# A change to a kernel

A Trainium2 kernel in raw Bass. Each change is traced through the code before it is run; then its result is given, and at the end why.

## The reference

~~~python
import numpy as np
import jax
import jax.numpy as jnp
def _softmax(x, axis=-1):
    return jax.nn.softmax(x, axis=axis)
def _gelu(x):
    return jax.nn.gelu(x, approximate=True)
def _silu(x):
    return jax.nn.silu(x)
def _sigmoid(x):
    return jax.nn.sigmoid(x)
def _layernorm(x, axis=-1, eps=1e-05):
    m = jnp.mean(x, axis=axis, keepdims=True)
    v = jnp.var(x, axis=axis, keepdims=True)
    return (x - m) / jnp.sqrt(v + eps)
def _scatter_add(tgt, idx, src, axis=0):
    return tgt.at[idx].add(src)
def _segment_sum(src, seg, n):
    return jax.ops.segment_sum(src, seg, n)
kernel_name = 'mk_early_fusion_d1_tok_img768_r4_cf69c9'
def setup_inputs(seed: int=0):
    np.random.seed(seed)
    _w = jnp.asarray
    def _rec_inputs():
        import jax
        import jax.numpy as jnp
        _rk = jax.random.key(seed)
        x = -0.000356955 + 1 * jax.random.normal(jax.random.fold_in(_rk, 1), (128, 3, 224, 224), jnp.float32)
        txt = -0.000642543 + 1.41352 * jax.random.normal(jax.random.fold_in(_rk, 2), (128, 77, 192), jnp.float32)
        return (x, txt)
    x, txt = _rec_inputs()
    def _L0_tok_setup():
        import jax, jax.numpy as jnp
        import numpy as np
        P = 16
        IMG = 224
        C = 3
        HID = 192
        NP = (IMG // P) ** 2
        PATCH_DIM = C * P * P
        def _extract_patches(images):
            B, c, H, Wd = images.shape
            x = images.reshape(B, c, H // P, P, Wd // P, P)
            x = x.transpose(0, 2, 4, 1, 3, 5)
            return x.reshape(B, H // P * (Wd // P), c * P * P)
        key = jax.random.key(seed)
        k1, k2, k3, k4 = jax.random.split(key, 4)
        images = jax.random.normal(k1, (128, C, IMG, IMG), dtype=jnp.float32)
        W = jax.random.normal(k2, (HID, PATCH_DIM), dtype=jnp.float32) * PATCH_DIM ** (-0.5)
        b = jax.random.normal(k3, (HID,), dtype=jnp.float32) * 0.01
        pos = jax.random.normal(k4, (1, NP, HID), dtype=jnp.float32)
        return {'images': images, 'W': W, 'b': b, 'pos': pos}
    _L0_tok_all = _L0_tok_setup()
    _L0_tok_in = {k: v for k, v in _L0_tok_all.items() if k in ('W', 'b', 'pos')}
    del _L0_tok_all
    def _L0_attn_setup():
        import jax, jax.numpy as jnp
        import numpy as np
        import math
        EMBED_DIM = 192
        NUM_HEADS = 12
        N_QUBITS = 96
        D_K = N_QUBITS // NUM_HEADS
        key = jax.random.key(seed)
        k1, k2, k3 = jax.random.split(key, 3)
        x = jax.random.normal(k1, (8, 256, EMBED_DIM), dtype=jnp.float32)
        theta = jax.random.uniform(k2, (N_QUBITS,), dtype=jnp.float32, minval=-math.pi, maxval=math.pi)
        W_combine = jax.random.normal(k3, (EMBED_DIM, N_QUBITS), dtype=jnp.float32) / math.sqrt(N_QUBITS)
        return {'x': x, 'theta': theta, 'W_combine': W_combine}
    _L0_attn_all = _L0_attn_setup()
    _L0_attn_in = {k: v for k, v in _L0_attn_all.items() if k in ('theta', 'W_combine')}
    del _L0_attn_all
    def _L0_ffn_setup():
        import jax, jax.numpy as jnp
        import numpy as np
        DIM = 192
        HIDDEN = 192
        NUM_EXPERTS = 4
        B, S = (16, 512)
        key = jax.random.key(seed)
        ks = jax.random.split(key, 7)
        sd = 1.0 / np.sqrt(DIM)
        sh = 1.0 / np.sqrt(HIDDEN)
        return {'x': jax.random.normal(ks[0], (B, S, DIM), dtype=jnp.float32), 'router_w': jax.random.uniform(ks[1], (DIM, NUM_EXPERTS), jnp.float32, -sd, sd), 'router_b': jax.random.uniform(ks[2], (NUM_EXPERTS,), jnp.float32, -sd, sd), 'w1': jax.random.uniform(ks[3], (NUM_EXPERTS, DIM, HIDDEN), jnp.float32, -sd, sd), 'b1': jax.random.uniform(ks[4], (NUM_EXPERTS, HIDDEN), jnp.float32, -sd, sd), 'w2': jax.random.uniform(ks[5], (NUM_EXPERTS, HIDDEN, DIM), jnp.float32, -sd, sd), 'b2': jax.random.uniform(ks[6], (NUM_EXPERTS, DIM), jnp.float32, -sd, sd)}
    _L0_ffn_all = _L0_ffn_setup()
    _L0_ffn_in = {k: v for k, v in _L0_ffn_all.items() if k in ('router_w', 'router_b', 'w1', 'b1', 'w2', 'b2')}
    del _L0_ffn_all
    return {'x': x, 'txt': txt, 'L0_tok_W': _L0_tok_in['W'], 'L0_tok_b': _L0_tok_in['b'], 'L0_tok_pos': _L0_tok_in['pos'], 'L0_attn_theta': _L0_attn_in['theta'], 'L0_attn_W_combine': _L0_attn_in['W_combine'], 'L0_ffn_router_w': _L0_ffn_in['router_w'], 'L0_ffn_router_b': _L0_ffn_in['router_b'], 'L0_ffn_w1': _L0_ffn_in['w1'], 'L0_ffn_b1': _L0_ffn_in['b1'], 'L0_ffn_w2': _L0_ffn_in['w2'], 'L0_ffn_b2': _L0_ffn_in['b2']}
def reference(x, txt, L0_tok_W, L0_tok_b, L0_tok_pos, L0_attn_theta, L0_attn_W_combine, L0_ffn_router_w, L0_ffn_router_b, L0_ffn_w1, L0_ffn_b1, L0_ffn_w2, L0_ffn_b2):
    import jax
    import jax.numpy as jnp
    def _L0_tok_ref(images, W, b, pos):
        import jax, jax.numpy as jnp
        import numpy as np
        P = 16
        IMG = 224
        C = 3
        HID = 192
        NP = (IMG // P) ** 2
        PATCH_DIM = C * P * P
        def _extract_patches(images):
            B, c, H, Wd = images.shape
            x = images.reshape(B, c, H // P, P, Wd // P, P)
            x = x.transpose(0, 2, 4, 1, 3, 5)
            return x.reshape(B, H // P * (Wd // P), c * P * P)
        patches = _extract_patches(images)
        emb = jnp.einsum('bnd,hd->bnh', patches, W) + b
        return emb + pos
    def _L0_attn_ref(x, theta, W_combine):
        import jax, jax.numpy as jnp
        import numpy as np
        import math
        EMBED_DIM = 192
        NUM_HEADS = 12
        N_QUBITS = 96
        D_K = N_QUBITS // NUM_HEADS
        B, S, _ = x.shape
        xs = x[..., :N_QUBITS]
        q_vecs = jnp.cos(xs) * jnp.cos(theta)
        q = q_vecs.reshape(B, S, NUM_HEADS, D_K).transpose(0, 2, 1, 3)
        scores = jnp.einsum('bhsd,bhtd->bhst', q, q) / math.sqrt(D_K)
        probs = jax.nn.softmax(scores, axis=-1)
        attn = jnp.einsum('bhst,bhtd->bhsd', probs, q)
        attn = attn.transpose(0, 2, 1, 3).reshape(B, S, N_QUBITS)
        return attn @ W_combine.T
    def _L0_ffn_ref(x, router_w, router_b, w1, b1, w2, b2):
        import jax, jax.numpy as jnp
        import numpy as np
        DIM = 192
        HIDDEN = 192
        NUM_EXPERTS = 4
        B, S = (16, 512)
        logits = jnp.einsum('bsd,de->bse', x, router_w) + router_b
        probs = jax.nn.softmax(logits, axis=-1)
        idx = jnp.argmax(probs, axis=-1)
        dispatch = jax.nn.one_hot(idx, NUM_EXPERTS, dtype=x.dtype)
        h = jnp.einsum('bsd,edh->besh', x, w1) + b1[None, :, None, :]
        h = jax.nn.gelu(h, approximate=False)
        y = jnp.einsum('besh,ehd->besd', h, w2) + b2[None, :, None, :]
        out = jnp.einsum('besd,bse->bsd', y, dispatch)
        out = out + x
        return out
    h = _L0_tok_ref(x, L0_tok_W, L0_tok_b, L0_tok_pos)
    h = jnp.concatenate([h, txt], axis=1)
    h = h + _L0_attn_ref(_layernorm(h, axis=-1), L0_attn_theta, L0_attn_W_combine)
    h = h + _L0_ffn_ref(_layernorm(h, axis=-1), L0_ffn_router_w, L0_ffn_router_b, L0_ffn_w1, L0_ffn_b1, L0_ffn_w2, L0_ffn_b2)
    return h
_drawn_inputs = setup_inputs
def setup_inputs(seed=0):
    import zlib
    import numpy as np
    out = dict(_drawn_inputs(seed))
    spreads = {}
    factors = {'L0_tok_b': 8.0, 'L0_ffn_b1': 8.0, 'L0_ffn_b2': 3.285}
    for name, (base, spread) in spreads.items():
        noise = np.random.default_rng([zlib.crc32(name.encode()), seed]).standard_normal(out[name].shape)
        drawn = base * np.exp(spread * noise) if base else spread * noise
        out[name] = jnp.asarray(drawn.astype(out[name].dtype))
    for name, factor in factors.items():
        out[name] = (out[name] * factor).astype(out[name].dtype)
    return out
~~~

## The kernel

This version passes the check below. Parts that the changes do not touch are left out, as marked.

~~~python
import numpy as np
import concourse.bass as bass
from concourse import mybir
from contextlib import ExitStack
f32 = mybir.dt.float32
f16 = mybir.dt.float16
ALU = mybir.AluOpType
ACT = mybir.ActivationFunctionType
AX = mybir.AxisListType
B = 128
SLOTS = 2
PAIRS = B // SLOTS
D = 192
TI, TX = 196, 77
T = TI + TX
TS, NT = 98, 3
TP = TS * NT
PD = 768
KP = PD // 128
NQ, NH, DK = 96, 12, 8
NG, HG = 3, 4
KC = 128
KR = T - 2 * KC
TK = 288
NE = 4
HC = NE * D // 128
# ... lines 27 to 31 left out
class At:
    def __init__(self, base, reg=None):
        self.base, self.reg = base, reg
    def n(self, per, c=0):
        v = per * self.base + c
        return v if self.reg is None else self.reg * per + v
    @property
    def first(self):
        return self.reg is None and self.base == 0
    @property
    def last(self):
        return self.reg is None and self.base == PAIRS - 1
    def next(self):
        return At(self.base + 1, self.reg)
    def prev(self):
        return At(self.base - 1, self.reg)
# ... lines 48 to 55 stand in the diff
        self.reg, self.start = reg, self.count
# ... lines 57 to 145 stand in the diff
            if name in mine:
                mine[name](i, *where)
    follow(first_steps())
    follow(pair_steps(At(0), False, True))
    turns = PAIRS - 2
    with eng.Fori(0, turns) as j:
        for t in tallies:
            t.enter(j)
        follow(pair_steps(At(1, j), True, True))
    for t in tallies:
        t.leave(turns)
    follow(pair_steps(At(PAIRS - 1), True, False))
    follow(last_steps())
def early_fusion_kernel(nc, patches, txt, w_patch, b_patch, pos, theta, w_combine, w_router,
                        b_router, w1, b1, w2, b2, out):
    ctx = ExitStack()
    with ctx:
        def sb(name, shape, dt=f32):
            return ctx.enter_context(nc.sbuf_tensor(name, shape, dt))
        def sem(name):
            return ctx.enter_context(nc.semaphore(name))
        w_patch_sb = sb("w_patch_sb", [128, KP, D])
        pos_sb = sb("pos_sb", [TS, 2, D])
        b_patch_sb = sb("b_patch_sb", [TS, D])
        cos_theta = sb("cos_theta", [TS, NQ])
        w_combine_sb = sb("w_combine_sb", [NQ, D])
# ... lines 172 to 174 left out
        w2_sb = sb("w2_sb", [128, HC, D])
        b2_sb = sb("b2_sb", [100, D])
        ident = sb("ident", [128, 128])
# ... lines 178 to 182 left out
        zero = sb("zero", [TS, 1])
        spare = sb("spare", [1, 1])
        x_sb = sb("x_sb", [128, SLOTS, KP, TI])
# ... lines 186 to 197 left out
        qa_T = sb("qa_T", [128, SLOTS, NG, TK], f16)
        qb_T = sb("qb_T", [128, SLOTS, NG, TK], f16)
        qa_rest = sb("qa_rest", [128, SLOTS, NG, 128], f16)
        q_T = sb("q_T", [NQ, SLOTS, 2 * KC + HG * 32])
# ... lines 202 to 207 left out
        attn = sb("attn", [TS, SLOTS, NT, NQ])
        attn_T = sb("attn_T", [NQ, TP])
        h1 = sb("h1", [TS, SLOTS, NT, D])
# ... lines 211 to 213 left out
        x2 = sb("x2", [TS, SLOTS, NT, D])
        resid = sb("resid", [TS, SLOTS, NT, D])
        x2_T = sb("x2_T", [100, 2, SLOTS, TP])
        logit = sb("logit", [TS, NT, NE])
        top = sb("top", [TS, NT])
        ranked = sb("ranked", [TS, NT, NE])
        best = sb("best", [TS, NT])
        onehot = sb("onehot", [TS, NT, 100])
        hidden = sb("hidden", [128, HC, SLOTS, TP])
# ... lines 223 to 231 stand in the diff
        consts_ready = sem("consts_ready")
# ... lines 233 to 255 stand in the diff
        @block.sync
        def _(sp):
            for dst, src in ((w_patch_sb[:], w_patch), (pos_sb[:], pos),
                             (b_patch_sb[:], b_patch.partition_broadcast(TS)),
                             (normed[:, 0, :], theta.partition_broadcast(TS)),
                             (w_combine_sb[:], w_combine), (w_router_sb[:], w_router),
                             (b_router_sb[:], b_router.partition_broadcast(TS)),
                             (w1_sb[0:96, 0, :], w1[0]), (w1_sb[0:96, 1, :], w1[1]),
                             (w2_sb[:], w2), (b2_sb[96:100, :], b2)):
                sp.dma_start(dst, src).then_inc(consts_loaded, 16)
            def load(i, s):
                b = i.n(SLOTS, s)
                if not i.first:
# ... lines 269 to 279 stand in the diff
            sp.wait_ge(consts_made, N_MADE)
            for e in range(NE):
                sp.dma_start(w1_sb[96 + e:97 + e, 1, e * D:(e + 1) * D], b1[e:e + 1, :]).then_inc(consts_loaded, 16)
            for s in range(SLOTS):
                load(At(0), s)
# ... lines 285 to 291 stand in the diff
        def _(pool):
            made = [0]
# ... lines 294 to 297 left out
            make(pool.memset(ident[:], 0.0))
# ... lines 299 to 318 left out
            for g in range(HG):
                for s in range(1):
                    make(pool.memset(v_rest[32 * g:32 * g + KR, :, :, 32 * g + DK:32 * g + DK + 1], 1.0))
            assert made[0] == N_MADE, made
            chain = Tally(2 * SLOTS)
            def link(ins):
                chain.add()
                ins.then_inc(pool_chain, 1)
                pool.wait_ge(pool_chain, chain.now())
# ... lines 328 to 335 stand in the diff
                pool.tensor_tensor(rstd[:, s, :], rstd[:, s, :], neg_half[:], ALU.pow).then_inc(done, 1)
            def rstd_1(i, s):
                inverse_deviation(rstd1, moments1, ln1_rstd, ln1_stats, i, s)
            def rstd_2(i, s):
                inverse_deviation(rstd2, moments2, ln2_rstd, ln2_stats, i, s)
            def copy_parts(i, s):
                pool.wait_ge(q_split, i.n(2, s + 1))
                pool.tensor_tensor(q_a[:, s, :, 0, :], q_b[:, s, :, 0, :],
                                   zero[:, :, None].to_broadcast([TS, NT * NH, DK]), ALU.add)
                for part in range(1, 4):
                    ins = pool.tensor_copy(q_a[:, s, :, part, :], q_b[:, s, :, part // 2, :])
                ins.then_inc(qa_ready, 1)
            def residual(i, s):
# ... lines 349 to 355 stand in the diff
            act.wait_ge(theta_cos, 1)
# ... lines 357 to 362 left out
            def exponential(i, s, u):
                n = s * UNITS + u
                act.wait_ge(scores_done, i.n(2 * UNITS, n + 1))
                if u == 0 and not i.first:
                    act.wait_ge(pv_done, i.n(2 * NG, NG * (s - 1)))
                group = NG * s + (u - 2) // HG
                if u >= 2 and (u - 2) % HG == 0 and not (i.first and group < 2):
                    act.wait_ge(pv_done, i.n(2 * NG, group - 1))
                src = pair_ps[n % 2]
# ... lines 372 to 375 left out
                else:
                    j, g = divmod(u - 2, HG)
                    a, b = probs[:, (NG * s + j) % 2, g], src[:, :, 0:T]
                act.activation(a, b, ACT.Exp, scale=DK ** -0.5).then_inc(exp_done, 1)
            def gelu(i, s, c):
                act.wait_ge(ffn1_done, i.n(6, 3 * s + c + 1))
                act.activation(hidden[:, 2 * c:2 * c + 2, s, 0:T], pair_ps[(3 * s + c) % 2][:, :, 0:T],
                               ACT.Gelu).then_inc(gelu_done, 1)
            run_steps(act, {"cos": cosine, "score": exponential, "ffn1": gelu}, [])
# ... lines 385 to 398 stand in the diff
                    link(dve.tensor_scalar(tmp, tmp, ROUND, -TWO_PI, ALU.subtract, ALU.mult))
                    link(dve.tensor_tensor(tmp, tmp, x, ALU.add))
                else:
                    link(dve.tensor_scalar(out, tmp, ROUND, -6.28125, ALU.subtract, ALU.mult))
                    link(dve.tensor_tensor(x, out, x, ALU.add))
                    link(dve.tensor_scalar(tmp, tmp, ROUND, 6.28125 - TWO_PI, ALU.subtract, ALU.mult))
                    link(dve.tensor_tensor(tmp, tmp, x, ALU.add))
                return dve.scalar_tensor_tensor(out, tmp, -1.0, tmp, ALU.mult, ALU.max)
            dve.wait_ge(consts_loaded, 16 * N_CONST_DMAS)
            dve.tensor_tensor(pos_sb[:], pos_sb[:], b_patch_sb[:, None, :].to_broadcast([TS, 2, D]),
                              ALU.add).then_inc(consts_ready, 1)
            reduce_angle(cos_x[:, 0, 0, :], normed[:, 0, :], turns_sb[:, 0, :], False).then_inc(theta_cos, 1)
# ... lines 411 to 421 stand in the diff
                link(ins)
                dve.memset(spare[:], 0.0)
                for t in range(NT):
# ... lines 425 to 431 stand in the diff
                dve.wait_ge(ln1_rstd, i.n(2, s + 1))
                for t in range(NT):
                    ins = dve.tensor_scalar(normed[:, t, :], h[:, s, t, 0:NQ], moments1[:, t, 0:1],
                                            rstd1[:, s, t:t + 1], ALU.subtract, ALU.mult)
                link(ins)
                reduce_angle(angle[:, s], normed[:], turns_sb[:], True).then_inc(angle_ready, 1)
            def split_q(i, s):
                dve.wait_ge(cos_ready, i.n(2, s + 1))
                link(dve.tensor_tensor(q[:, s], cos_x[:, s], cos_theta[:, None, :].to_broadcast([TS, NT, NQ]), ALU.mult))
                qv = q[:, s].rearrange("p t (h d) -> p (t h) d", d=DK)
                link(dve.tensor_copy(q_b[:, s, :, 0, :], qv))
# ... lines 443 to 495 stand in the diff
                for t in range(NT):
                    ins = dve.tensor_scalar(x2[:, s, t, :], h1[:, s, t, :], moments2[:, t, 0:1],
# ... lines 498 to 527 stand in the diff
                            "combine": add_attention, "ln2_stats": moments_2, "ln2_apply": norm_2,
                            "x2T": read_x2T, "logits": choose, "hotT": read_hotT, "ffn2": finish},
                      [chain, jobs])
        @block.tensor
# ... lines 532 to 584 stand in the diff
                    pe.wait_ge(gelu_done, i.n(6, n - 1))
                dst = pair_ps[n % 2]
                if u < 2:
                    for x, j in enumerate((0, 1) if u == 0 else (2,)):
                        ins = pe.matmul(dst[:, x, 0:T], qa_rest[:, s, j, :], qb_T[:, s, j, 0:T], start=True, stop=True)
                else:
                    j, g = divmod(u - 2, HG)
                    for c in range(2):
                        ins = pe.matmul(dst[:, c, 0:T], qa_T[32 * g:32 * g + 32, s, j, KC * c:KC * c + KC],
                                        qb_T[32 * g:32 * g + 32, s, j, 0:T], start=True, stop=True)
                ins.then_inc(scores_done, 1)
# ... lines 596 to 604 stand in the diff
                    for g in range(HG):
                        ins = pe.matmul(bank4[32 * g:32 * g + DK + 1, 0:T], v[:, s, c, HG * j + g, :],
                                        probs[:, n % 2, g, c, :], start=False, stop=c == 1)
# ... lines 608 to 659 stand in the diff
                    pe.wait_ge(gelu_done, i.n(6, n - 1))
                for x in range(2):
                    m = 128 * (2 * c + x)
                    pe.matmul(pair_ps[n % 2][:, x, 0:T], w1_sb[0:96, 0, m:m + 128], x2_T[0:96, 0, s, 0:T],
                              start=True, stop=False)
# ... lines 665 to 688 stand in the diff
def kernel(x, txt, L0_tok_W, L0_tok_b, L0_tok_pos, L0_attn_theta, L0_attn_W_combine, L0_ffn_router_w,
           L0_ffn_router_b, L0_ffn_w1, L0_ffn_b1, L0_ffn_w2, L0_ffn_b2):
    import concourse.bacc as bacc
    from concourse.bass_utils import run_bass_kernel_spmd
# ... lines 693 to 717 left out
~~~

## The check

Each version is built for the chip and then run in the instruction-level simulator with its race detector on. The run must end, and the outputs must be finite and agree with the reference within bounds. A version can fail by a data race, a semaphore race, a deadlock, NaN or inf, wrong values, a read of memory that it has not written, or a refusal by the build. The simulator fills memory that was never written with NaN and refuses most reads of bytes that still belong to an earlier tile.

## Change 1, to the kernel above

~~~diff
--- before.py
+++ after.py
@@ -48,8 +48,9 @@
 class Tally:
     def __init__(self, per_loop):
         self.count, self.per_loop, self.reg, self.start = 0, per_loop, None, 0
-    def now(self):
-        return self.count if self.reg is None else self.reg * self.per_loop + self.count
+    def now(self, more=0):
+        n = self.count + more
+        return n if self.reg is None else self.reg * self.per_loop + n
     def add(self):
         self.count += 1
     def enter(self, reg):
@@ -57,89 +58,88 @@
     def leave(self, turns):
         assert self.count - self.start == self.per_loop, (self.count - self.start, self.per_loop)
         self.count, self.reg = self.start + turns * self.per_loop, None
-def attention_steps(i, s, between):
+JOBS = {"patch": 1, "qaT": 1, "qbT": 1, "qfT": 1, "vT": 1, "norm": 1, "attnT": 1, "combine": 2,
+        "x2T": 2, "logits": 1, "hotT": 1, "ffn2": 1}
+JOBS_PER_PAIR = SLOTS * (5 + NG + 1 + 2 + 2 + 1 + 1 + NT)
+BANKS = 3
+assert JOBS_PER_PAIR % BANKS == 0
+def attention_steps(i, s, after):
     for u in range(UNITS):
         yield ("score", i, s, u)
-        if u in (8, 12):
-            yield ("pv", i, s, (u - 8) // 4)
-        if u in (9, 13):
-            yield ("norm", i, s, (u - 9) // 4)
-        yield from between.get(u, [])
-def ffn2_fill(between, g, s, units):
-    for p, u in enumerate(units):
-        between.setdefault(u, []).append(("ffn2", g, s, p, len(units)))
+        yield from after.get(u, [])
 def pair_steps(i, has_prev, has_next):
-    fill = {}
-    if has_prev:
-        ffn2_fill(fill, i.prev(), 0, range(0, 13))
-    yield from attention_steps(i, 0, fill)
-    fill = {0: [("pv", i, 0, 2)], 1: [("norm", i, 0, 2)], 2: [("attnT", i, 0)],
-            3: [("combine", i, 0), ("ln2_stats", i, 0)], 4: [("ln2_apply", i, 0)],
-            5: [("x2T", i, 0)], 6: [("logits", i, 0)], 7: [("hotT", i, 0)]}
-    if has_prev:
-        ffn2_fill(fill, i.prev(), 1, range(6, 14))
-    yield from attention_steps(i, 1, fill)
-    g = i.next()
+    p, g = i.prev(), i.next()
+    def ffn2(s, t):
+        return [("ffn2", p, s, t)] if has_prev else []
+    yield from ffn2(0, 0)
+    yield from attention_steps(i, 0, {
+        2: ffn2(0, 1), 3: [("keep", i, 0)], 5: [("keep", i, 1)], 7: [("pv", i, 0, 0)], 8: ffn2(0, 2), 9: [("norm", i, 0, 0)],
+        11: [("pv", i, 0, 1)], 13: [("norm", i, 0, 1)]})
+    yield from attention_steps(i, 1, {
+        1: [("pv", i, 0, 2)], 2: ffn2(1, 0), 3: [("norm", i, 0, 2)], 5: [("attnT", i, 0)],
+        6: [("combine", i, 0), ("ln2_stats", i, 0)], 7: [("pv", i, 1, 0)],
+        8: ffn2(1, 1) + [("ln2_apply", i, 0)], 9: [("norm", i, 1, 0)],
+        10: ffn2(1, 2), 11: [("pv", i, 1, 1), ("x2T", i, 0)], 12: [("logits", i, 0)],
+        13: [("norm", i, 1, 1)]})
     yield ("pv", i, 1, 2)
+    yield ("hotT", i, 0)
     if has_next:
         yield ("txt", g, 0)
-        yield ("patch", g, 0, 0)
+        yield ("patch", g, 0)
     yield ("norm", i, 1, 2)
     if has_next:
-        yield ("patch", g, 0, 1)
         yield ("ln1_stats", g, 0)
+        yield ("txt", g, 1)
+        yield ("patch", g, 1)
     yield ("attnT", i, 1)
     if has_next:
-        yield ("patch", g, 1, 0)
         yield ("ln1_apply", g, 0)
+    yield ("ffn1", i, 0, 0)
     yield ("combine", i, 1)
     yield ("ln2_stats", i, 1)
     if has_next:
-        yield ("txt", g, 1)
-        yield ("patch", g, 1, 1)
+        yield ("cos", g, 0)
+        yield ("ln1_stats", g, 1)
     yield ("ln2_apply", i, 1)
     if has_next:
-        yield ("ln1_stats", g, 1)
-    yield ("x2T", i, 1)
-    if has_next:
         yield ("ln1_apply", g, 1)
-        yield ("cos", g, 0)
         yield ("cos", g, 1)
-    yield ("ffn1", i, 0, 0)
-    yield ("logits", i, 1)
     yield ("ffn1", i, 0, 1)
-    yield ("hotT", i, 1)
     if has_next:
         yield ("q", g, 0)
     yield ("ffn1", i, 0, 2)
-    if has_next:
+    yield ("x2T", i, 1)
+    if has_next:
+        yield ("qbT", g, 0)
+        yield ("qaT", g, 0)
+    yield ("logits", i, 1)
+    if has_next:
+        yield ("qfT", g, 0)
         yield ("q", g, 1)
-        yield ("qaT", g, 0)
-        yield ("qbT", g, 0)
+    yield ("hotT", i, 1)
+    if has_next:
+        yield ("vT", g, 0)
     yield ("ffn1", i, 1, 0)
     if has_next:
-        yield ("qfT", g, 0)
+        yield ("qbT", g, 1)
         yield ("qaT", g, 1)
-        yield ("vT", g, 0)
+        yield ("qfT", g, 1)
     yield ("ffn1", i, 1, 1)
     if has_next:
-        yield ("qbT", g, 1)
-        yield ("qfT", g, 1)
+        yield ("vT", g, 1)
     yield ("ffn1", i, 1, 2)
-    if has_next:
-        yield ("vT", g, 1)
 def first_steps():
     g = At(0)
     for s in range(SLOTS):
         yield ("txt", g, s)
-        yield ("patch", g, s, 0)
-        yield ("patch", g, s, 1)
+        yield ("patch", g, s)
         for step in ("ln1_stats", "ln1_apply", "cos", "q", "qaT", "qbT", "qfT", "vT"):
             yield (step, g, s)
 def last_steps():
     g = At(PAIRS - 1)
     for s in range(SLOTS):
-        yield ("ffn2", g, s, 0, 1)
+        for t in range(NT):
+            yield ("ffn2", g, s, t)
 def run_steps(eng, mine, tallies):
     def follow(steps):
         for name, i, *where in steps:
@@ -223,9 +223,7 @@
         o_sb = sb("o_sb", [TS, SLOTS, NT, D])
         pair_ps = [ctx.enter_context(nc.psum_tensor(f"pair_ps{n}", [128, 2, 512], f32)) for n in (0, 1)]
         bank4 = ctx.enter_context(nc.psum_tensor("bank4", [128, 512], f32))
-        wide = ctx.enter_context(nc.psum_tensor("wide", [128, 1024], f32))
-        narrow = ctx.enter_context(nc.psum_tensor("narrow", [128, 512], f32))
-        narrow16 = narrow[:, :].bitcast(f16)
+        job_banks = [ctx.enter_context(nc.psum_tensor(f"job_bank{n}", [128, 512], f32)) for n in range(BANKS)]
         consts_loaded = sem("consts_loaded")
         consts_made = sem("consts_made")
         theta_cos = sem("theta_cos")
@@ -233,23 +231,17 @@
         x_loaded = [sem(f"x_loaded{s}") for s in range(SLOTS)]
         txt_loaded = [sem(f"txt_loaded{s}") for s in range(SLOTS)]
         stored = [sem(f"stored{s}") for s in range(SLOTS)]
-        patch_done, patch_read = sem("patch_done"), sem("patch_read")
-        txt_placed = sem("txt_placed")
+        txt_placed, kept = sem("txt_placed"), sem("kept")
         ln1_stats, ln1_rstd, angle_ready, cos_ready = (
             sem("ln1_stats"), sem("ln1_rstd"), sem("angle_ready"), sem("cos_ready"))
         q_split, qa_ready = sem("q_split"), sem("qa_ready")
         scores_done, exp_done = sem("scores_done"), sem("exp_done")
         pv_done, pv_read = sem("pv_done"), sem("pv_read")
-        narrow_done, narrow_read = sem("narrow_done"), sem("narrow_read")
-        combine_done, h1_ready = sem("combine_done"), sem("h1_ready")
+        job_done, job_read = sem("job_done"), sem("job_read")
         ln2_stats, ln2_rstd, x2_ready, resid_ready = (
             sem("ln2_stats"), sem("ln2_rstd"), sem("x2_ready"), sem("resid_ready"))
-        x2T_done, x2T_ready = sem("x2T_done"), sem("x2T_ready")
-        hot_ready = sem("hot_ready")
         ffn1_done, gelu_done = sem("ffn1_done"), sem("gelu_done")
-        ffn2_done, o_ready = sem("ffn2_done"), sem("o_ready")
         dve_chain, pool_chain = sem("dve_chain"), sem("pool_chain")
-        NARROW_PER_PAIR = SLOTS * (NG + 3 + 4)
         N_CONST_DMAS = 11 + NE
         N_MADE = 26
         block = ctx.enter_context(nc.Block())
@@ -269,11 +261,12 @@
                     sp.wait_ge(ln1_stats, i.n(2, s - 1))
                 sp.dma_start(x_sb[:, s], patches[b]).then_inc(x_loaded[s], 16)
                 sp.dma_start(txt_sb[0:TX, s, :], txt[b]).then_inc(txt_loaded[s], 16)
-            def store(i, s, part, parts):
-                if part != parts - 1:
+            jobs = Tally(JOBS_PER_PAIR)
+            def store(i, s, t):
+                if t != NT - 1:
                     return
                 b = i.n(SLOTS, s)
-                sp.wait_ge(o_ready, i.n(2, s + 1))
+                sp.wait_ge(job_read, jobs.now())
                 sp.dma_start(out[b, 0:TI].rearrange("(t p) d -> p t d", p=TS),
                              o_sb[:, s, 0:2, :]).then_inc(stored[s], 16)
                 sp.dma_start(out[b, TI:T], o_sb[0:TX, s, 2, :]).then_inc(stored[s], 16)
@@ -285,7 +278,14 @@
             def load_next(i, s, u):
                 if u == 0 and not i.last:
                     load(i.next(), s)
-            run_steps(sp, {"score": load_next, "ffn2": store}, [])
+            def count(name):
+                def step(i, *where):
+                    for _ in range(JOBS[name]):
+                        jobs.add()
+                    if name == "ffn2":
+                        store(i, *where)
+                return step
+            run_steps(sp, {"score": load_next} | {name: count(name) for name in JOBS}, [jobs])
             for s in range(SLOTS):
                 sp.wait_ge(stored[s], 32 * PAIRS)
         @block.gpsimd
@@ -328,8 +328,13 @@
             def place_text(i, s):
                 pool.wait_ge(txt_loaded[s], i.n(16, 16))
                 if not i.first:
-                    pool.wait_ge(h1_ready, i.n(2, s - 1))
+                    pool.wait_ge(kept, i.n(2, s - 1))
                 pool.tensor_tensor(h[:, s, 2, :], txt_sb[:, s, :], zero[:].to_broadcast([TS, D]), ALU.add).then_inc(txt_placed, 1)
+            def keep(i, s):
+                pool.wait_ge(ln1_stats, i.n(2, s + 1))
+                flat = "p t d -> p (t d)"
+                pool.tensor_tensor(h1[:, s].rearrange(flat), h[:, s].rearrange(flat),
+                                   zero[:].to_broadcast([TS, NT * D]), ALU.add).then_inc(kept, 1)
             def inverse_deviation(rstd, moments, done, stats, i, s):
                 pool.wait_ge(stats, i.n(2, s + 1))
                 link(pool.tensor_tensor(rstd[:, s, :], moments[:, :, 1], eps[:], ALU.add))
@@ -349,7 +354,7 @@
                 pool.wait_ge(x2_ready, i.n(2, s + 1))
                 pool.tensor_tensor(resid[:, s], h1[:, s], x2[:, s], ALU.add).then_inc(resid_ready, 1)
             run_steps(pool, {"txt": place_text, "ln1_stats": rstd_1, "ln2_stats": rstd_2,
-                             "q": copy_parts, "ln2_apply": residual}, [chain])
+                             "keep": keep, "q": copy_parts, "ln2_apply": residual}, [chain])
         @block.scalar
         def _(act):
             act.wait_ge(consts_made, N_MADE)
@@ -385,14 +390,17 @@
         @block.vector
         def _(dve):
             chain = Tally(16 * SLOTS)
-            jobs = Tally(NARROW_PER_PAIR)
+            jobs = Tally(JOBS_PER_PAIR)
+            read_at = {}
             def link(ins):
                 chain.add()
                 ins.then_inc(dve_chain, 1)
                 dve.wait_ge(dve_chain, chain.now())
-            def narrow_result():
+            def job_result():
+                bank = job_banks[jobs.count % BANKS]
                 jobs.add()
-                dve.wait_ge(narrow_done, jobs.now())
+                dve.wait_ge(job_done, jobs.now())
+                return bank
             def reduce_angle(out, x, tmp, exact_turns):
                 link(dve.tensor_scalar(tmp, x, 1 / TWO_PI, ROUND, ALU.mult, ALU.add))
                 if exact_turns:
@@ -411,11 +419,12 @@
             dve.wait_ge(theta_cos, 2)
             dve.wait_ge(consts_made, N_MADE)
             dve.wait_ge(consts_ready, 1)
-            def embed(i, s, t):
-                if t == 1:
-                    dve.wait_ge(patch_done, i.n(2, s + 1))
-                    src = bank4[0:TS, :].rearrange("p (t c) -> p t c", t=2)[:, :, 0:D]
-                    dve.tensor_tensor(h[:, s, 0:2, :], src, pos_sb[:], ALU.add).then_inc(patch_read, 1)
+            def embed(i, s):
+                if not i.first:
+                    dve.wait_ge(kept, i.n(2, s - 1))
+                src = job_result()[0:TS, :].rearrange("p (t c) -> p t c", t=2)[:, :, 0:D]
+                dve.tensor_tensor(h[:, s, 0:2, :], src, pos_sb[:], ALU.add).then_inc(job_read, 1)
+                read_at["h", s] = jobs.now()
             def moments(x, stats, mom, done):
                 for t in range(NT):
                     ins = dve.bn_stats(stats[:, t, :], x[:, t, :])
@@ -425,7 +434,7 @@
                     ins = dve.bn_aggr(mom[:, t, :], stats[:, t, :])
                 ins.then_inc(done, 1)
             def moments_1(i, s):
-                dve.wait_ge(patch_read, i.n(2, s + 1))
+                dve.wait_ge(job_read, read_at["h", s])
                 dve.wait_ge(txt_placed, i.n(2, s + 1))
                 moments(h[:, s], stats1, moments1, ln1_stats)
             def angles(i, s):
@@ -443,53 +452,51 @@
                 dve.tensor_copy(q_b[:, s, :, 2, :], qv)
                 dve.tensor_tensor(q_b[:, s, :, 1, :], qv, q_b[:, s, :, 0, :], ALU.subtract)
                 dve.tensor_tensor(q_b[:, s, :, 3, :], qv, q_b[:, s, :, 0, :], ALU.subtract).then_inc(q_split, 1)
-            def parts_T(dst):
-                src = narrow16[:, 0:NG * TP].rearrange("p (j t) -> p j t", j=NG)[:, :, 0:T]
-                return dve.tensor_copy(dst, src)
+            def read_parts_T(dst, src):
+                return dve.tensor_copy(dst, src[:, 0:NG * TP].rearrange("p (j t) -> p j t", j=NG)[:, :, 0:T])
             def read_qaT(i, s):
-                narrow_result()
-                parts_T(qa_T[:, s, :, 0:T])
+                src = job_result()[:, :].bitcast(f16)
+                read_parts_T(qa_T[:, s, :, 0:T], src)
                 for g in range(HG):
-                    src = narrow16[32 * g:32 * g + 32, 0:NG * TP].rearrange("p (j t) -> p j t", j=NG)
-                    ins = dve.tensor_copy(qa_rest[32 * g:32 * g + 32, s, :, 32 * g:32 * g + KR], src[:, :, 2 * KC:T])
-                ins.then_inc(narrow_read, 1)
+                    part = src[32 * g:32 * g + 32, 0:NG * TP].rearrange("p (j t) -> p j t", j=NG)
+                    ins = dve.tensor_copy(qa_rest[32 * g:32 * g + 32, s, :, 32 * g:32 * g + KR], part[:, :, 2 * KC:T])
+                ins.then_inc(job_read, 1)
             def read_qbT(i, s):
-                narrow_result()
-                parts_T(qb_T[:, s, :, 0:T]).then_inc(narrow_read, 1)
+                read_parts_T(qb_T[:, s, :, 0:T], job_result()[:, :].bitcast(f16)).then_inc(job_read, 1)
             def read_qfT(i, s):
-                narrow_result()
-                dve.tensor_copy(q_T[:, s, 0:2 * KC], narrow[0:NQ, 0:2 * KC])
+                src = job_result()
+                dve.tensor_copy(q_T[:, s, 0:2 * KC], src[0:NQ, 0:2 * KC])
                 dve.tensor_copy(q_T[:, s, 2 * KC:].rearrange("p (g t) -> p g t", g=HG)[:, :, 0:KR],
-                                narrow[0:NQ, 2 * KC:T][:, None, :].to_broadcast([NQ, HG, KR])).then_inc(narrow_read, 1)
+                                src[0:NQ, 2 * KC:T][:, None, :].to_broadcast([NQ, HG, KR])).then_inc(job_read, 1)
             def read_vT(i, s):
-                narrow_result()
+                src = job_result()
                 dve.tensor_copy(v[:, s, :, :, 0:DK].rearrange("p c h d -> p (c h) d"),
-                                narrow[:, 0:2 * NQ].rearrange("p (x d) -> p x d", d=DK))
+                                src[:, 0:2 * NQ].rearrange("p (x d) -> p x d", d=DK))
                 for g in range(HG):
-                    src = narrow[32 * g:32 * g + 32, 2 * NQ:3 * NQ].rearrange("p (j x) -> p j x", j=NG)
+                    part = src[32 * g:32 * g + 32, 2 * NQ:3 * NQ].rearrange("p (j x) -> p j x", j=NG)
                     ins = dve.tensor_copy(v_rest[32 * g:32 * g + 32, s, :, 32 * g:32 * g + DK],
-                                          src[:, :, DK * g:DK * g + DK])
-                ins.then_inc(narrow_read, 1)
+                                          part[:, :, DK * g:DK * g + DK])
+                ins.then_inc(job_read, 1)
             def read_pv(i, s, j):
                 n = NG * s + j
                 dve.wait_ge(pv_done, i.n(2 * NG, n + 1))
                 dve.tensor_copy(o_T[:, n % 2, 0:T], bank4[:, 0:T]).then_inc(pv_read, 1)
             def normalise(i, s, j):
-                narrow_result()
-                src = narrow[0:TS, 0:NT * 128].rearrange("p (t g x) -> p t g x", t=NT, g=HG)
+                src = job_result()[0:TS, 0:NT * 128].rearrange("p (t g x) -> p t g x", t=NT, g=HG)
                 link(dve.reciprocal(recip[:], src[:, :, :, DK].rearrange("p t g -> p (t g)")))
                 dst = attn[:, s, :, 32 * j:32 * j + 32].rearrange("p t (g d) -> p t g d", d=DK)
                 rv = recip[:].rearrange("p (t g) -> p t g", t=NT)[:, :, :, None].to_broadcast([TS, NT, HG, DK])
-                dve.tensor_tensor(dst, src[:, :, :, 0:DK], rv, ALU.mult).then_inc(narrow_read, 1)
+                dve.tensor_tensor(dst, src[:, :, :, 0:DK], rv, ALU.mult).then_inc(job_read, 1)
             def read_attnT(i, s):
-                narrow_result()
-                dve.tensor_copy(attn_T[:], narrow[0:NQ, 0:TP]).then_inc(narrow_read, 1)
-            wide_tiles = wide[0:TS, :].rearrange("p (t c) -> p t c", t=4)[:, 0:NT, 0:D]
+                dve.tensor_copy(attn_T[:], job_result()[0:NQ, 0:TP]).then_inc(job_read, 1)
             def add_attention(i, s):
-                dve.wait_ge(combine_done, i.n(2, s + 1))
-                dve.tensor_tensor(h1[:, s], wide_tiles, h[:, s], ALU.add).then_inc(h1_ready, 1)
+                src = job_result()[0:TS, :].rearrange("p (t c) -> p t c", t=2)[:, :, 0:D]
+                dve.wait_ge(kept, i.n(2, s + 1))
+                dve.tensor_tensor(h1[:, s, 0:2, :], src, h1[:, s, 0:2, :], ALU.add).then_inc(job_read, 1)
+                dve.tensor_tensor(h1[:, s, 2, :], job_result()[0:TS, 0:D], h1[:, s, 2, :], ALU.add).then_inc(job_read, 1)
+                read_at["h1", s] = jobs.now()
             def moments_2(i, s):
-                dve.wait_ge(h1_ready, i.n(2, s + 1))
+                dve.wait_ge(job_read, read_at["h1", s])
                 moments(h1[:, s], stats2, moments2, ln2_stats)
             def norm_2(i, s):
                 dve.wait_ge(ln2_rstd, i.n(2, s + 1))
@@ -498,30 +505,26 @@
                                             rstd2[:, s, t:t + 1], ALU.subtract, ALU.mult)
                 ins.then_inc(x2_ready, 1)
             def read_x2T(i, s):
-                dve.wait_ge(x2T_done, i.n(2, s + 1))
-                dve.tensor_copy(x2_T[0:96, :, s, :],
-                                wide[0:96, :].rearrange("p (c t) -> p c t", c=2)[:, :, 0:TP]).then_inc(x2T_ready, 1)
+                for c in range(2):
+                    dve.tensor_copy(x2_T[0:96, c, s, :], job_result()[0:96, 0:TP]).then_inc(job_read, 1)
             def choose(i, s):
-                narrow_result()
-                src = narrow[0:TS, 0:NT * NE].rearrange("p (t e) -> p t e", e=NE)
+                src = job_result()[0:TS, 0:NT * NE].rearrange("p (t e) -> p t e", e=NE)
                 link(dve.tensor_tensor(logit[:], src, b_router_sb[:, None, :].to_broadcast([TS, NT, NE]), ALU.add))
                 link(dve.tensor_reduce(top[:], logit[:], AX.X, ALU.max))
                 link(dve.tensor_tensor(ranked[:], logit[:], top[:, :, None].to_broadcast([TS, NT, NE]), ALU.is_equal))
                 link(dve.tensor_tensor(ranked[:], ranked[:], order[:, None, :].to_broadcast([TS, NT, NE]), ALU.mult))
                 link(dve.tensor_reduce(best[:], ranked[:], AX.X, ALU.max))
                 dve.tensor_tensor(onehot[:, :, 96:100], ranked[:], best[:, :, None].to_broadcast([TS, NT, NE]),
-                                  ALU.is_equal).then_inc(narrow_read, 1)
+                                  ALU.is_equal).then_inc(job_read, 1)
             def read_hotT(i, s):
-                narrow_result()
-                dve.tensor_copy(x2_T[96:100, 1, s, :], narrow[96:100, 0:TP]).then_inc(narrow_read, 1)
-            def finish(i, s, part, parts):
-                if part != parts - 1:
-                    return
-                dve.wait_ge(ffn2_done, i.n(2, s + 1))
-                dve.wait_ge(resid_ready, i.n(2, s + 1))
-                if not i.first:
-                    dve.wait_ge(stored[s], i.n(32))
-                dve.tensor_tensor(o_sb[:, s], wide_tiles, resid[:, s], ALU.add).then_inc(o_ready, 1)
+                dve.tensor_copy(x2_T[96:100, 1, s, :], job_result()[96:100, 0:TP]).then_inc(job_read, 1)
+            def finish(i, s, t):
+                src = job_result()
+                if t == 0:
+                    dve.wait_ge(resid_ready, i.n(2, s + 1))
+                    if not i.first:
+                        dve.wait_ge(stored[s], i.n(32))
+                dve.tensor_tensor(o_sb[:, s, t, :], src[0:TS, 0:D], resid[:, s, t, :], ALU.add).then_inc(job_read, 1)
             run_steps(dve, {"patch": embed, "ln1_stats": moments_1, "ln1_apply": angles, "q": split_q,
                             "qaT": read_qaT, "qbT": read_qbT, "qfT": read_qfT, "vT": read_vT,
                             "pv": read_pv, "norm": normalise, "attnT": read_attnT,
@@ -532,53 +535,53 @@
         def _(pe):
             pe.wait_ge(consts_made, N_MADE)
             pe.wait_ge(consts_loaded, 16 * N_CONST_DMAS)
-            jobs = Tally(NARROW_PER_PAIR)
-            def narrow_free():
-                if jobs.reg is not None or jobs.count:
-                    pe.wait_ge(narrow_read, jobs.now())
+            jobs = Tally(JOBS_PER_PAIR)
+            read_at = {}
+            def job_bank():
+                bank = job_banks[jobs.count % BANKS]
                 jobs.add()
-            def patch(i, s, t):
-                if t == 0:
-                    pe.wait_ge(x_loaded[s], i.n(16, 16))
-                    if s == 1:
-                        pe.wait_ge(patch_read, i.n(2, 1))
-                    elif not i.first:
-                        pe.wait_ge(pv_read, i.n(2 * NG))
-                for k in range(KP):
-                    ins = pe.matmul(bank4[0:TS, 256 * t:256 * t + D], x_sb[:, s, k, TS * t:TS * t + TS],
-                                    w_patch_sb[:, k, :], start=k == 0, stop=k == KP - 1)
-                if t == 1:
-                    ins.then_inc(patch_done, 1)
+                if jobs.reg is not None or jobs.count > BANKS:
+                    pe.wait_ge(job_read, jobs.now(-BANKS))
+                return bank
+            def patch(i, s):
+                pe.wait_ge(x_loaded[s], i.n(16, 16))
+                bank = job_bank()
+                for t in range(2):
+                    for k in range(KP):
+                        ins = pe.matmul(bank[0:TS, 256 * t:256 * t + D], x_sb[:, s, k, TS * t:TS * t + TS],
+                                        w_patch_sb[:, k, :], start=k == 0, stop=k == KP - 1)
+                ins.then_inc(job_done, 1)
             def parts_T(src, s):
+                dst = job_bank()[:, :].bitcast(f16)
                 for j in range(NG):
                     for t in range(NT):
                         at = t * NH + HG * j
-                        ins = pe.transpose(narrow16[:, j * TP + t * TS:j * TP + (t + 1) * TS],
+                        ins = pe.transpose(dst[:, j * TP + t * TS:j * TP + (t + 1) * TS],
                                            src[:, s, at:at + HG].rearrange("p h x d -> p (h x d)"),
                                            ident16[0:TS, 0:TS])
-                ins.then_inc(narrow_done, 1)
+                ins.then_inc(job_done, 1)
             def qaT(i, s):
                 pe.wait_ge(qa_ready, i.n(2, s + 1))
-                narrow_free()
                 parts_T(q_a, s)
             def qbT(i, s):
                 pe.wait_ge(q_split, i.n(2, s + 1))
-                narrow_free()
                 parts_T(q_b, s)
             def qfT(i, s):
-                narrow_free()
-                for t in range(NT):
-                    ins = pe.transpose(narrow[0:NQ, TS * t:TS * t + TS], q[:, s, t, :], ident[0:TS, 0:TS])
-                ins.then_inc(narrow_done, 1)
+                bank = job_bank()
+                for t in range(NT):
+                    ins = pe.transpose(bank[0:NQ, TS * t:TS * t + TS], q[:, s, t, :], ident[0:TS, 0:TS])
+                ins.then_inc(job_done, 1)
+                read_at["q_T", s] = jobs.now()
             def vT(i, s):
-                narrow_free()
+                bank = job_bank()
+                pe.wait_ge(job_read, read_at["q_T", s])
                 for c in range(2):
-                    pe.transpose(narrow[:, NQ * c:NQ * c + NQ], q_T[:, s, KC * c:KC * c + KC], ident[0:NQ, 0:NQ])
-                pe.transpose(narrow[:, 2 * NQ:3 * NQ], q_T[:, s, 2 * KC:], ident[0:NQ, 0:NQ]).then_inc(narrow_done, 1)
+                    pe.transpose(bank[:, NQ * c:NQ * c + NQ], q_T[:, s, KC * c:KC * c + KC], ident[0:NQ, 0:NQ])
+                pe.transpose(bank[:, 2 * NQ:3 * NQ], q_T[:, s, 2 * KC:], ident[0:NQ, 0:NQ]).then_inc(job_done, 1)
             def score(i, s, u):
                 n = s * UNITS + u
-                if u == 0:
-                    pe.wait_ge(narrow_read, jobs.now())
+                if u == 0 and s == 0:
+                    pe.wait_ge(job_read, jobs.now(0 if i.first else -1))
                 if n >= 2:
                     pe.wait_ge(exp_done, i.n(2 * UNITS, n - 1))
                 elif not i.first:
@@ -596,9 +599,7 @@
             def pv(i, s, j):
                 n = NG * s + j
                 pe.wait_ge(exp_done, i.n(2 * UNITS, UNITS * s + 2 + HG * (j + 1)))
-                if n == 0:
-                    pe.wait_ge(patch_read, i.n(2, 2))
-                else:
+                if n > 0 or not i.first:
                     pe.wait_ge(pv_read, i.n(2 * NG, n))
                 pe.matmul(bank4[:, 0:T], v_rest[:, s, j, :], probs_rest[:, s, j, :], start=True, stop=False)
                 for c in range(2):
@@ -608,52 +609,56 @@
                 ins.then_inc(pv_done, 1)
             def norm(i, s, j):
                 pe.wait_ge(pv_read, i.n(2 * NG, NG * s + j + 1))
-                narrow_free()
-                for t in range(NT):
-                    ins = pe.transpose(narrow[0:TS, 128 * t:128 * t + 128],
+                bank = job_bank()
+                for t in range(NT):
+                    ins = pe.transpose(bank[0:TS, 128 * t:128 * t + 128],
                                        o_T[:, (NG * s + j) % 2, TS * t:TS * t + TS], ident[:])
-                ins.then_inc(narrow_done, 1)
+                ins.then_inc(job_done, 1)
+                read_at["attn", s] = jobs.now()
             def attnT(i, s):
-                narrow_free()
-                for t in range(NT):
-                    ins = pe.transpose(narrow[0:NQ, TS * t:TS * t + TS], attn[:, s, t, :], ident[0:TS, 0:TS])
-                ins.then_inc(narrow_done, 1)
+                bank = job_bank()
+                pe.wait_ge(job_read, read_at["attn", s])
+                for t in range(NT):
+                    ins = pe.transpose(bank[0:NQ, TS * t:TS * t + TS], attn[:, s, t, :], ident[0:TS, 0:TS])
+                ins.then_inc(job_done, 1)
+                read_at["attn_T", s] = jobs.now()
             def combine(i, s):
-                pe.wait_ge(narrow_read, jobs.now())
-                if not i.first:
-                    pe.wait_ge(o_ready, i.n(2, s - 1))
-                elif s == 1:
-                    pe.wait_ge(x2T_ready, 1)
-                for t in range(NT):
-                    ins = pe.matmul(wide[0:TS, 256 * t:256 * t + D], attn_T[:, TS * t:TS * t + TS],
-                                    w_combine_sb[:], start=True, stop=True)
-                ins.then_inc(combine_done, 1)
+                for tiles in ((0, 1), (2,)):
+                    bank = job_bank()
+                    pe.wait_ge(job_read, read_at["attn_T", s])
+                    for x, t in enumerate(tiles):
+                        ins = pe.matmul(bank[0:TS, 256 * x:256 * x + D], attn_T[:, TS * t:TS * t + TS],
+                                        w_combine_sb[:], start=True, stop=True)
+                    ins.then_inc(job_done, 1)
             def x2T(i, s):
                 pe.wait_ge(x2_ready, i.n(2, s + 1))
                 for c in range(2):
+                    bank = job_bank()
                     for t in range(NT):
-                        ins = pe.transpose(wide[0:96, 512 * c + TS * t:512 * c + TS * t + TS],
-                                           x2[:, s, t, 96 * c:96 * c + 96], ident[0:TS, 0:TS])
-                ins.then_inc(x2T_done, 1)
+                        ins = pe.transpose(bank[0:96, TS * t:TS * t + TS], x2[:, s, t, 96 * c:96 * c + 96],
+                                           ident[0:TS, 0:TS])
+                    ins.then_inc(job_done, 1)
+                read_at["x2_T", s] = jobs.now()
             def logits(i, s):
-                pe.wait_ge(x2T_ready, i.n(2, s + 1))
-                narrow_free()
+                bank = job_bank()
+                pe.wait_ge(job_read, read_at["x2_T", s])
                 for t in range(NT):
                     for c in range(2):
-                        ins = pe.matmul(narrow[0:TS, NE * t:NE * t + NE], x2_T[0:96, c, s, TS * t:TS * t + TS],
+                        ins = pe.matmul(bank[0:TS, NE * t:NE * t + NE], x2_T[0:96, c, s, TS * t:TS * t + TS],
                                         w_router_sb[:, c, :], start=c == 0, stop=c == 1)
-                ins.then_inc(narrow_done, 1)
-            hot_at = [None, None]
+                ins.then_inc(job_done, 1)
+                read_at["onehot", s] = jobs.now()
             def hotT(i, s):
-                narrow_free()
-                for t in range(NT):
-                    ins = pe.transpose(narrow[0:100, TS * t:TS * t + TS], onehot[:, t, :], ident[0:TS, 0:TS])
-                ins.then_inc(narrow_done, 1)
-                hot_at[s] = jobs.now()
+                bank = job_bank()
+                pe.wait_ge(job_read, read_at["onehot", s])
+                for t in range(NT):
+                    ins = pe.transpose(bank[0:100, TS * t:TS * t + TS], onehot[:, t, :], ident[0:TS, 0:TS])
+                ins.then_inc(job_done, 1)
+                read_at["hot_T", s] = jobs.now()
             def ffn1(i, s, c):
                 n = 3 * s + c
                 if c == 0:
-                    pe.wait_ge(narrow_read, hot_at[s])
+                    pe.wait_ge(job_read, read_at["hot_T", s])
                 if n < 2:
                     pe.wait_ge(exp_done, i.n(2 * UNITS, 2 * UNITS - 1 + n))
                 else:
@@ -665,24 +670,14 @@
                     ins = pe.matmul(pair_ps[n % 2][:, x, 0:T], w1_sb[0:100, 1, m:m + 128], x2_T[0:100, 1, s, 0:T],
                                     start=False, stop=True)
                 ins.then_inc(ffn1_done, 1)
-            def ffn2(i, s, part, parts):
-                total = NT * (HC + 1)
-                if part == 0:
+            def ffn2(i, s, t):
+                if t == 0:
                     pe.wait_ge(gelu_done, i.n(6, 3 * s + 3))
-                    if parts == 1 and s == 1:
-                        pe.wait_ge(o_ready, i.n(2, 1))
-                    else:
-                        pe.wait_ge(x2T_ready, i.n(2, 2 + s))
-                for k in range(part * total // parts, (part + 1) * total // parts):
-                    t, m = divmod(k, HC + 1)
-                    dst = wide[0:TS, 256 * t:256 * t + D]
-                    tok = slice(TS * t, TS * t + TS)
-                    if m < HC:
-                        ins = pe.matmul(dst, hidden[:, m, s, tok], w2_sb[:, m, :], start=m == 0, stop=False)
-                    else:
-                        ins = pe.matmul(dst, x2_T[96:100, 1, s, tok], b2_sb[96:100, :], start=False, stop=True)
-                if part == parts - 1:
-                    ins.then_inc(ffn2_done, 1)
+                dst = job_bank()[0:TS, 0:D]
+                tok = slice(TS * t, TS * t + TS)
+                for m in range(HC):
+                    pe.matmul(dst, hidden[:, m, s, tok], w2_sb[:, m, :], start=m == 0, stop=False)
+                pe.matmul(dst, x2_T[96:100, 1, s, tok], b2_sb[96:100, :], start=False, stop=True).then_inc(job_done, 1)
             run_steps(pe, {"patch": patch, "qaT": qaT, "qbT": qbT, "qfT": qfT, "vT": vT, "score": score,
                            "pv": pv, "norm": norm, "attnT": attnT, "combine": combine, "x2T": x2T,
                            "logits": logits, "hotT": hotT, "ffn1": ffn1, "ffn2": ffn2}, [jobs])
~~~

### Trace

1. Hunks in order.
 - `Tally.now(more)` gains an offset.
 - `JOBS`, `BANKS = 3` and a new step order arrive, with `keep` and `ffn2` cut per tile t.
 - PSUM: `wide` and `narrow` become three `job_banks`. The many done/read semaphores become `job_done`, `job_read` and `kept`.
 - SP counts jobs and stores after `job_read`.
 - Pool gains `keep` (h to h1), and `place_text` waits on `kept`.
 - DVE: `job_result`, in-place `add_attention`, `read_at`, `finish` per tile.
 - PE: `job_bank`, `read_at`; `patch` leaves bank4; `score`, `pv`, `combine`, `ffn2` get changed waits.

2. Space. The old PSUM was 4 banks (`pair_ps`) + 1 + 2 + 1 = 8. The new is 4 + 1 + 3 = 8. Each job stays inside one bank: patch ends at column 448, parts_T needs 3·294 = 882 f16 of 1024, norm 384 fp32, vT 288. It fits.

3. Job count. Per slot it is 5+3+1+2+2+1+1+3 = 18, so 36 per pair, divisible by 3. `first_steps` gives 10; pair 0 adds 36−6 = 30, so the loop enters at count 40. The body holds ffn2 6, norm 6, attnT 2, combine 4, x2T 4, logits 2, hotT 2 and the next pair's 10, which is 36. `leave` asserts that on PE, DVE and SP. The last pair adds 26 and `last_steps` 6. The static bank `count % BANKS` holds on each trip because 36 mod 3 = 0.

4. Does each job signal once? On PE, `combine` and `x2T` increment `job_done` inside their loops of two; the others once, on their last instruction. On DVE, `combine` gives two `job_read`, `x2T` two, `read_qaT` and `read_vT` only on the final `ins`, `choose` on its last link. Counts match. Job 4 waits `job_read >= 1`, job n waits n−3, and PE and DVE walk the same order. Reads finish before the bank is rewritten, because VectorE is strict FIFO and the increment is on the last reading instruction or after it.

5. Can a `read_at` value be stale from an earlier trip? Within one body: qfT before vT, norm(s,2) before attnT, attnT before combine, x2T before logits, logits before hotT, hotT before ffn1, patch before ln1_stats, combine before ln2_stats. The keys carry s, so interleaved norm(i,1,0) does not disturb slot 0. Every use follows a set in the same body, and the last pair sets its own again.

6. `score` waits only at s == 0. For the first pair `now(0)` is 10, all vT reads. Later, `ffn2(p,0,0)` precedes it, so `now(-1)` ends exactly at vT(g,1). That covers qa_T, qb_T and v of both slots; slot 1 needs no more.

7. `place_text` formerly waited on `h1_ready`, which followed the DVE's `angles` read of h. Now it waits on `kept`, and `keep` waits only on `ln1_stats`, before `angles`. Is `angles(i-1,s)` still ahead of the write into h? Pool's own order holds `copy_parts(i-1,s)` with `pool.wait_ge(q_split, i.n(2, s + 1))` before `keep(i-1,s)`; `split_q` follows `angles` on the DVE. That wait orders it.

8. `embed` overwrites h tiles 0 and 1. `dve.wait_ge(kept, i.n(2, s - 1))`: pair 1 slot 0 gives 1, slot 1 gives 2, exactly pair 0's keeps. It does not overtake Pool's read.

9. `keep(i,s)` overwrites h1. Prior readers: `norm_2(i-1,1)` comes after `ln1_stats(g,1)` in the new order, so that semaphore alone does not cover it. Pool's `residual(i-1,1)` comes earlier in Pool's program and waits `x2_ready` = 2(i−1)+2, incremented by the last `norm_2` tile. `keep` reads all of h: `ln1_stats` follows the embed read and `txt_placed`. Its operands are SBUF, `zero` broadcast as in `place_text`, with shape [98,576]. Legal for Pool.

10. `add_attention` waits `kept >= 2i+s+1` before its in-place add; `moments_2` waits for both increments through `read_at["h1", s]`. Output and input are the same pattern, element by element.

11. bank4 now serves only pv. The wait `pv_read >= 6i+n` covers every earlier copy, pair boundaries included; n = 0 of the first pair has no predecessor. o_T's two slots: norm(n−2) always stands before pv(n) on PE, and `read_pv` waits `pv_done`.

12. Exp against pv. With 14 units, pv j needs exp 6, 10, 14 and stands after scores 7, 11 and slot 1's unit 1. Exp unit 10 of slot 0 waits pv_done 6i+1, pv at 7; score 12 is the first needing that exp. Group 3 needs pv at 11, group 4 pv at slot 1 unit 1, group 5 pv at slot 1 unit 7. No cycle appears.

13. Single buffers. `attn_T` is rewritten for slot 1 only after attnT(i,1) is done, behind combine(i,0). `onehot` is rewritten at logits(i,1), behind hotT(i,0). `moments1` goes stats 0, apply 0, stats 1, apply 1. `x2_T` slot 0 rows 96:100 are rewritten at hotT(i,0), after ffn2(p,0,2); slot 1 at hotT(i,1), after ffn2(p,1,2). `hidden` slot writes wait `ffn1_done`, later on PE than those reads.

14. `qfT` has no own q wait; qbT(g,s), with `pe.wait_ge(q_split, ...)`, precedes it in the body, qaT/qbT in `first_steps`. The DVE chain remains 1+1+3+2+3+1+5 = 16 links a slot.

15. Store: SP counts the t = 2 job and then waits `job_read` at it, so all three o_sb tiles are written. `finish` at t == 0 waits `stored[s]` at 32p; for p = At(0,j), j = 0, that is 0. resid is rewritten only after `x2_ready(i,s)`, which the DVE raises after `finish(p,s,2)`. SP loads need `ln1_stats` of the current pair, already behind. Each engine's waits point back in the common step order, so a deadlock finds no start.

16. Accumulation: in patch the t = 0 group closes before t = 1 sets start; the logits and combine groups are also sequential, so clearing the bank's bits harms no open sum. The regions the DVE reads are those just written. Padding memsets of o_T, q_T and txt_sb are in left-out lines, and their use is unchanged.

17. Weighing: no fault was found. The riskiest new access is `keep` writing h1 slot 1 against `norm_2(i-1,1)`, closed by `pool.wait_ge(x2_ready, i.n(2, s + 1))`; next is `place_text` over h, closed by the `q_split` wait. The forecast is a pass.

Verdict before the run: it passes the check (chance of passing: 90 in 100).

### Result

The version passed the check.

## Why change 1 passed

A near version gave wrong values:

~~~text
output 0 (128, 273, 192): relative error 5.638e-01 (under 2e-2 is asked for); farthest at (29, 169, 109): 5.96729850769043 for -5.934765338897705
~~~

From that version to this one (the hunks that bear on the fault; 2 others are left out):

~~~diff
--- before.py
+++ after.py
@@ -74,5 +74,5 @@
     yield from ffn2(0, 0)
     yield from attention_steps(i, 0, {
-        2: ffn2(0, 1), 7: [("pv", i, 0, 0)], 8: ffn2(0, 2), 9: [("norm", i, 0, 0)],
+        2: ffn2(0, 1), 3: [("keep", i, 0)], 5: [("keep", i, 1)], 7: [("pv", i, 0, 0)], 8: ffn2(0, 2), 9: [("norm", i, 0, 0)],
         11: [("pv", i, 0, 1)], 13: [("norm", i, 0, 1)]})
     yield from attention_steps(i, 1, {
@@ -329,6 +329,11 @@
                 pool.wait_ge(txt_loaded[s], i.n(16, 16))
                 if not i.first:
-                    pool.wait_ge(ln2_stats, i.n(2, s - 1))
+                    pool.wait_ge(kept, i.n(2, s - 1))
                 pool.tensor_tensor(h[:, s, 2, :], txt_sb[:, s, :], zero[:].to_broadcast([TS, D]), ALU.add).then_inc(txt_placed, 1)
+            def keep(i, s):
+                pool.wait_ge(ln1_stats, i.n(2, s + 1))
+                flat = "p t d -> p (t d)"
+                pool.tensor_tensor(h1[:, s].rearrange(flat), h[:, s].rearrange(flat),
+                                   zero[:].to_broadcast([TS, NT * D]), ALU.add).then_inc(kept, 1)
             def inverse_deviation(rstd, moments, done, stats, i, s):
                 pool.wait_ge(stats, i.n(2, s + 1))
@@ -416,4 +421,6 @@
             dve.wait_ge(consts_ready, 1)
             def embed(i, s):
+                if not i.first:
+                    dve.wait_ge(kept, i.n(2, s - 1))
                 src = job_result()[0:TS, :].rearrange("p (t c) -> p t c", t=2)[:, :, 0:D]
                 dve.tensor_tensor(h[:, s, 0:2, :], src, pos_sb[:], ALU.add).then_inc(job_read, 1)
@@ -485,6 +492,7 @@
             def add_attention(i, s):
                 src = job_result()[0:TS, :].rearrange("p (t c) -> p t c", t=2)[:, :, 0:D]
-                dve.tensor_tensor(h1[:, s, 0:2, :], src, h[:, s, 0:2, :], ALU.add).then_inc(job_read, 1)
-                dve.tensor_tensor(h1[:, s, 2, :], job_result()[0:TS, 0:D], h[:, s, 2, :], ALU.add).then_inc(job_read, 1)
+                dve.wait_ge(kept, i.n(2, s + 1))
+                dve.tensor_tensor(h1[:, s, 0:2, :], src, h1[:, s, 0:2, :], ALU.add).then_inc(job_read, 1)
+                dve.tensor_tensor(h1[:, s, 2, :], job_result()[0:TS, 0:D], h1[:, s, 2, :], ALU.add).then_inc(job_read, 1)
                 read_at["h1", s] = jobs.now()
             def moments_2(i, s):
~~~

The new order puts `("patch", g, 1)` ahead of `("combine", i, 1)`. On the vector engine, `embed` therefore overwrites `h[:, 1, 0:2, :]` with the next pair's embedding before `add_attention` adds the residual for the current pair.

The near version still added `h[:, s, 0:2, :]` there. Both instructions sit in one queue and in a fixed order, and `angles(g,0)` between them runs `link`, whose wait on `dve_chain` covers `embed`, so this was a wrong value and not a race. The message fits: batch 29 is odd, hence slot 1 of pair 14, and token 169 is below 196, hence in tile 1, which `embed` writes. The text tile was held back by `pool.wait_ge(ln2_stats, i.n(2, s - 1))`. Slot 0 was safe because `("combine", i, 0)` runs long before `("patch", g, 0)`.

This version copies `h` into `h1` in `keep`, at slot 0's units 3 and 5, and `add_attention` adds to `h1` in place. `embed` waits for `kept` at `i.n(2, s - 1)`, so the copy has read `h` first. `add_attention` waits for `i.n(2, s + 1)`, so the copy has landed. The deciding rule comes from the code: a value used after its buffer is refilled must be saved first. The passing kernel before the change had `("combine", i, 1)` ahead of `("patch", g, 1, 1)`, whose `embed` did the write.

The trace in hindsight. The forecast was right. Steps 8 and 10 decided it: `embed` waits for `kept`, and the sum is taken in `h1` after `kept`. Neither says that `embed(g,1)` now precedes `add_attention(i,1)`, which is why the copy must exist; step 9 checks only the copy's own accesses, that `h` is filled before it is read and that `h1` is free to be written. Step 4 is false in "`choose` on its last link": the increment is on the final `tensor_tensor` to `onehot`, which is not wrapped in `link`; one increment per job still holds. The counts of 36 jobs per pair, 40 at loop entry and 16 links a slot recount correctly. Step 16 rests on left-out lines for the padding memsets. The result settles, for the simulator, the doubts over bank reuse and deadlock; a run on a chip is not run.

To carry over. When a reordered pipeline refills a buffer before the current item's last use of it, check that the value was saved, that the refill waits for the save's read, and that the user waits for the save's write.
